# A change to a kernel

A Trainium2 kernel in raw Bass. Each change is traced through the code before it is run; then its result is given, and at the end why.

## The inputs

The reference program's inputs, by name, type and shape:

~~~text
x: float32 [50000, 256]
src: int32 [25000]
dst: int32 [25000]
edge_weight: float32 [25000]
L0_gnn_W1: float32 [256, 256]
L0_gnn_a_src1: float32 [4, 64]
L0_gnn_a_dst1: float32 [4, 64]
L0_gnn_b1: float32 [256]
L0_gnn_W2: float32 [256, 256]
L0_gnn_a_src2: float32 [4, 64]
L0_gnn_a_dst2: float32 [4, 64]
L0_gnn_b2: float32 [256]
L1_gnn_Wq: float32 [256, 256]
L1_gnn_Wk: float32 [256, 256]
L1_gnn_Wv: float32 [256, 256]
L2_gnn_W: float32 [256, 256]
L2_gnn_b: float32 [256]
L2_gnn_mag_w: float32 [1, 256]
L2_gnn_mag_b: float32 [1]
L2_gnn_attn_w: float32 [1, 512]
L3_gnn_W6: float32 [256, 256]
L3_gnn_b6: float32 [256]
L3_gnn_W7: float32 [256, 256]
L3_gnn_b7: float32 [256]
L3_gnn_Wp: float32 [256, 256]
L3_gnn_bp: float32 [256]
~~~

## The kernel

This version passes the check below. Parts that the changes do not touch are left out, as marked.

~~~python
import concourse.bass as bass
from concourse import mybir
from contextlib import ExitStack
F32 = mybir.dt.float32
I32 = mybir.dt.int32
ALU = mybir.AluOpType
ACT = mybir.ActivationFunctionType
AX = mybir.AxisListType
P = 128
D = 256
KB = D // P
UNROLL = 2
G = 4
CH = 7
# ... lines 15 to 19 left out
def hold(eng, sem, value, passed):
    base = 0
    if type(sem) is Running:
        sem, base = sem.sem, sem.base
    if type(value) is int:
        if value > 0:
            eng.wait_ge(sem, base + value)
    else:
        eng.wait_ge(sem, value + base)
        eng.sem_inc(passed, 1)
class Running:
    def __init__(self, sem):
        self.sem, self.base = sem, 0
class At:
    def __init__(self, n, turn, s):
        self.n, self.turn, self.s = n, turn, s
    def back(self, lag):
        return At(self.n - lag, self.turn + (self.s - lag) // UNROLL, (self.s - lag) % UNROLL)
# ... lines 38 to 43 left out
    def alive(self, count):
        return type(self.n) is not int or 0 <= self.n < count
def pipeline(eng, count, depth, body):
    lo = -(-(depth + 2) // UNROLL) * UNROLL
    turns = (count - 1 - lo) // UNROLL
    if turns < 1:
        lo, turns = 0, 0
    for n in range(lo):
        body(At(n, n // UNROLL, n % UNROLL))
    if turns:
        with eng.Fori(0, turns) as k:
            for s in range(UNROLL):
                body(At(k * UNROLL + (lo + s), k + lo // UNROLL, s))
    for n in range(lo + turns * UNROLL, count + depth):
        body(At(n, n // UNROLL, n % UNROLL))
# ... lines 59 to 61 left out
class Chain:
    def __init__(self, eng, sem):
        self.eng, self.sem, self.n = eng, sem, 0
# ... lines 65 to 83 left out
    V = nc.vector
# ... lines 85 to 103 left out
    V = nc.vector
# ... lines 105 to 123 left out
    V = nc.vector
# ... lines 125 to 136 left out
    V = nc.vector
# ... lines 138 to 148 left out
def gnn_program(nc, x, src, dst, edge_weight, W1, a_src1, a_dst1, b1, W2, a_src2, a_dst2, b2,
                Wq, Wk, Wv, WL, bL, mag_w, mag_b, attn_w, W6, b6, W7, b7, Wp, bp, out):
    N, E = x.shape[0], src.shape[0]
    NC = -(-E // (P * CH))
    T = NC * CH
    EP = T * P
# ... lines 155 to 157 left out
    OOB = N + 4096
    NG = T // G
    U = -(-N // (G * P))
    UPART = (N - (U - 1) * G * P) // G
    NCOL = G * U
    assert CQ <= P and NCOL <= 512 and N % G == 0 and T % G == 0
    def dram(name, shape):
        return nc.dram_tensor(name, shape, F32, kind="Internal").ap()
    F1 = dram("F1", (N, F1W))
    F2 = dram("F2", (N + EP, F2W))
# ... lines 168 to 174 stand in the diff
    DSTF = dram("DSTF", (T, P))
    CONT = dram("CONT", (T, P))
    ctx = ExitStack()
    with ctx:
        def sb(name, shape, dt=F32, on=ctx):
            return on.enter_context(nc.sbuf_tensor(name, shape, dt))
        ident = sb("ident", [P, P])
        last_row = sb("last_row", [P, P])
# ... lines 183 to 189 stand in the diff
        w_self = sb("w_self", [P, T, HQ])
        w1 = sb("w1", [P, KB, F2W])
# ... lines 192 to 203 left out
        rbp = sb("rbp", [P, D])
        gcn_const = sb("gcn_const", [P, D])
# ... lines 206 to 212 stand in the diff
        scattered_out = running("scattered")
        placed = ctx.enter_context(nc.semaphore("placed"))
# ... lines 215 to 231 left out
            def sb(self, name, shape, dt=F32):
                return sb(name + self.tag, shape, dt, self.st)
            def ps(self, name, shape, dt=F32):
                return self.st.enter_context(nc.psum_tensor(name + self.tag, shape, dt))
# ... lines 236 to 243 left out
        with Phase() as ph:
# ... lines 245 to 255 left out
            ps_t = ph.ps("ps_t", [P, 512])
# ... lines 257 to 262 left out
            with nc.Block() as block:
                def load_rows(eng, to, flat, n):
                    full, count = n // P, 0
# ... lines 266 to 271 left out
                    if n % P:
                        q = full % P
                        eng.dma_start(to[q:q + 1, full // P, 0:n % P],
                                      flat[full * P:n].rearrange("(a n) -> a n", a=1)).then_inc(s_ids, 16)
# ... lines 276 to 320 left out
                def _(pool):
# ... lines 322 to 332 left out
                    nc.gpsimd.affine_select(out=ident[:, :], in_=ident[:, :], compare_op=ALU.not_equal, fill=1.0,
                                            base=0, pattern=[[-1, P]], channel_multiplier=1).then_inc(s_id, 1)
# ... lines 335 to 372 left out
                def _(dve):
# ... lines 374 to 394 left out
                    dve.wait_ge(s_pe, 6)
# ... lines 396 to 403 stand in the diff
                    link(V.tensor_copy(relu_bt[:, :, :].rearrange("p a b -> p (a b)"), ps_t[:, 0:D]))
                    dve.sem_inc(s_v, 1)
                    dve.wait_ge(s_pe, 9)
                    link(V.tensor_tensor(gcn_const[:, :], ps_t[:, 256:512], rbp[:, :], ALU.add))
                    for w, a, b in ((w1, av[0], av[1]), (w2, av[2], av[3])):
                        for off, vec in ((D, a), (D + 4, b)):
                            for k in range(KB):
                                link(V.tensor_tensor(prod[:, k, :], w[:, k, 0:D], vec[:, :], ALU.mult))
                                link(V.tensor_reduce(w[:, k, off:off + 4],
                                                     prod[:, k, :].rearrange("p (h c) -> p h c", h=4),
                                                     axis=AX.X, op=ALU.add))
# ... lines 415 to 444 left out
        with Phase() as ph:
# ... lines 446 to 455 left out
            own_row = ph.sb("own_row", [NP_, NJ, PW], I32)
            edge_row = ph.sb("edge_row", [P, T, PW], I32)
# ... lines 458 to 460 left out
            t7_out = ph.sem("t7_out")
# ... lines 462 to 479 stand in the diff
                        .then_inc(s_iota, 1)
                    nc.gpsimd.iota(own_row[:, :, :], [[1, NJ], [0, PW]], base=0, channel_multiplier=NJ)\
                        .then_inc(s_iota, 1)
                    nc.gpsimd.iota(edge_row[:, :, :], [[P, T], [0, PW]], base=N, channel_multiplier=1)\
                        .then_inc(s_iota, 1)
                    bound = pool.to_reg(N - 1)
                    pool.wait_ge(s_iota, 3)
                    pool.wait_ge(place_out, 16)
                    for t in range(T):
                        nc.gpsimd.indirect_dma_start(
                            out=PLACE, in_=edge_row[:, t, :], in_offset=None,
# ... lines 491 to 494 left out
                def _(dve):
# ... lines 496 to 508 left out
                    def group(at):
                        hold(dve, hots_used, at.n - 1, ph.passed["dve"])
                        for t in range(G):
                            col = bass.ds(at.n * G + t, 1)
# ... lines 513 to 534 left out
        with Phase() as ph:
            xin = ph.sb("xin", [P, 2, G, D])
            xb = ph.sb("xb", [P, 2, G, D])
            x1 = ph.sb("x1", [P, 2, G, D])
# ... lines 539 to 547 left out
            sq = ph.sb("sq", [P, G, D])
            ho = ph.sb("ho", [P, 2, G, F2W])
            x3o = ph.sb("x3o", [P, 2, G, D])
            oo = ph.sb("oo", [P, 2, G, D])
# ... lines 552 to 554 left out
            rt, nm = ph.sb("rt", [P, 2, 3 * G]), ph.sb("nm", [P, 2, 2 * G])
            n2, em, th = ph.sb("n2", [P, G]), ph.sb("em", [P, G]), ph.sb("th", [P, G])
# ... lines 557 to 562 stand in the diff
            f1_out, f2_out, h2_out = ph.slots("f1_out", 2), ph.slots("f2_out", 2), ph.slots("h2_out", 2)
# ... lines 564 to 570 stand in the diff
                np_ = UPART if at.n == U - 1 else P
                return (table[at.n * G * P:at.n * G * P + G * np_, :].rearrange("(p r) w -> p (r w)", r=G), np_)
# ... lines 573 to 579 left out
            READ = {"b": s["f2_h"], "a": s["f1_h"], "c": s["hr_h"]}
# ... lines 581 to 593 left out
            with nc.Block() as block:
                @block.sync
                def _(sp):
                    ps = ph.passed["sp"]
                    def unit(at):
# ... lines 599 to 619 left out
                        if j.alive(U):
                            view, np_ = rows_of(HL, j)
                            hold(sp, s["ho"], j.n + 1, ps)
                            sp.dma_start(view, flat(ho, j.slot, np_)).then_inc(hl_out[j.slot], 16)
                            view, np_ = rows_of(X3, j)
                            hold(sp, s["x3"], j.n + 1, ps)
                            sp.dma_start(view, flat(x3o, j.slot, np_)).then_inc(x3_out[j.slot], 16)
                            view, np_ = rows_of(out, j)
                            hold(sp, s["oo"], j.n + 1, ps)
                            sp.dma_start(view, flat(oo, j.slot, np_)).then_inc(o_out[j.slot], 16)
                    pipeline(sp, U, 4, unit)
                    for group in (f1_out, f2_out, h2_out, hl_out, x3_out, o_out):
                        for k in range(2):
                            sp.wait_ge(group[k], 16 * ((U + 1 - k) // 2))
                @block.gpsimd
# ... lines 635 to 640 stand in the diff
                    cells = PLACE.rearrange("n (w a) -> (n w) a", a=1)
                    share = -(-T // U)
                    def find_places(n):
                        for t in range(n * share, min((n + 1) * share, T)):
                            for k in range(2):
                                nc.gpsimd.indirect_dma_start(
                                    out=place[:, t, k:k + 1], out_offset=None, in_=cells,
                                    in_offset=bass.IndirectOffsetOnAxis(ap=place_ix[:, t, k:k + 1], axis=0),
                                    bounds_check=bound, oob_is_err=False).then_inc(place_in, 16)
                    def unit(at):
                        j = at.back(4)
                        if j.alive(U):
                            hold(pool, s["x3"], j.n + 1, pp)
                            hold(pool, o_out[j.slot], 16 * j.use, pp)
                            nc.gpsimd.tensor_tensor(oo[:, j.slot, :, :], x3o[:, j.slot, :, :],
                                                    wide(gcn_const, D, G), ALU.add).then_inc(s["oo"], 1)
# ... lines 657 to 665 left out
                        if b.alive(U):
# ... lines 667 to 674 left out
                            last.then_inc(s["x1"], 1)
# ... lines 676 to 720 left out
                def _(act):
                    pa = ph.passed["act"]
                    act.wait_ge(s["pad"], 1)
                    nc.scalar.activation(warm[:, :], warm[:, :], ACT.Exp).then_inc(s["warm"], 1)
                    act.wait_ge(s["warm"], 1)
# ... lines 726 to 730 left out
                    def copy_f2(b, q):
                        hold(act, s["mmb_h"], b.n * 2 + (q + 1), pa)
                        nc.scalar.activation(f2o[:, b.slot, 2 * q:2 * q + 2, :], mm[PAIR["b", q]][:, :, 0:F2W],
                                             ACT.Copy).then_inc(s["f2_h"], 1)
                    def unit(at):
# ... lines 736 to 741 left out
                        if d.alive(U):
# ... lines 743 to 746 left out
                            nc.scalar.activation(em[:, :], em[:, :], ACT.Exp, scale=-1.0).then_inc(s["sq"], 1)
# ... lines 748 to 758 left out
                        for r in range(G):
                            if a.alive(U):
                                relu = nc.scalar.activation(h1[:, r, :], xin[:, a.slot, r, :], ACT.Relu,
                                                            bias=nm[:, at.slot, r:r + 1],
                                                            scale=rt[:, at.slot, r:r + 1])
                                if r % 2:
                                    relu.then_inc(s["h1_h"], 1)
                            if d.alive(U) and r == 1:
                                hold(act, s["unc"], d.n + 1, pa)
                                nc.scalar.activation(th[:, :], unc[:, :], ACT.Tanh).then_inc(s["tanh"], 1)
# ... lines 769 to 772 left out
                        if c.alive(U):
                            hold(act, h2_out[c.slot], 16 * c.use, pa)
                            for r in range(G):
                                last = nc.scalar.activation(h2[:, c.slot, r, :], x1[:, c.slot, r, :], ACT.Relu,
                                                            bias=nm[:, at.slot, G + r:G + r + 1],
                                                            scale=rt[:, at.slot, G + r:G + r + 1])
                            last.then_inc(s["h2"], 1)
                        if a.alive(U):
                            hold(act, f1_out[a.slot], 16 * a.use, pa)
                            hold(act, s["zm"], a.n - 1, pa)
                            for q in range(2):
                                hold(act, s["mma_h"], a.n * 2 + (q + 1), pa)
                                nc.scalar.activation(f1o[:, a.slot, 2 * q:2 * q + 2, 0:F2W],
                                                     mm[PAIR["a", q]][:, :, 0:F2W], ACT.Copy)\
                                    .then_inc(s["f1_h"], 1)
                        if c.alive(U):
                            copy_turned(at, "c", c, 2)
                        if d.alive(U):
                            hold(act, hl_out[d.slot], 16 * d.use, pa)
                            for r in range(G):
                                last = nc.scalar.activation(ho[:, d.slot, r, :], hr[:, r, :], ACT.Copy,
                                                            scale=fac[:, r:r + 1])
                            last.then_inc(s["ho"], 1)
                    pipeline(act, U, 3, unit)
                @block.vector
                def _(dve):
# ... lines 799 to 808 left out
                    def unit(at):
# ... lines 810 to 824 left out
                        if d.alive(U):
                            hold(dve, s["ho"], d.n, pv)
                            for q in range(2):
                                hold(dve, s["mmc_h"], d.n * 2 + (q + 1), pv)
                                V.tensor_tensor(hr[:, 2 * q:2 * q + 2, :], mm[PAIR["c", q]][:, :, 0:F2W],
                                                wide(rbl, F2W, 2), ALU.add).then_inc(s["hr_h"], 1)
                            hold(dve, s["hr_h"], d.n * 2 + 2, pv)
                            V.tensor_scalar(em[:, :], hr[:, :, 258], -87.0, None, ALU.max).then_inc(s["em"], 1)
# ... lines 833 to 840 left out
                        if a.alive(U) or c.alive(U):
                            V.scalar_tensor_tensor(nm[:, at.slot, :], mean[:, :], -0.5, rsq[:, 0:2 * G],
                                                   ALU.mult, ALU.mult).then_inc(s["stats"], 1)
                        steps = magnitude(nc, link, fac[:, :], em[:, :], rsq[:, 2 * G:3 * G], un[:, :], unc[:, :],
                                          n2[:, :])
                        if d.alive(U):
                            take(steps)
                            dve.sem_inc(s["unc"], 1)
# ... lines 849 to 853 left out
                            for r in range(G):
                                last = V.scalar_tensor_tensor(x3o[:, d.slot, r, :], hr[:, r, 0:D], ga[:, r:r + 1],
                                                              x1[:, d.slot, r, :], ALU.mult, ALU.add)
                            last.then_inc(s["x3"], 1)
                        if at.back(-1).alive(U):
                            x_stats(at.back(-1))
                        if b.alive(U):
                            hold(dve, s["x1"], b.n + 1, pv)
                            for r in range(G):
                                V.bn_stats(st[:, G + r, :], x1[:, b.slot, r, :])
                    pipeline(dve, U, 3, unit)
                    dve.wait_ge(place_in, 32 * T)
# ... lines 866 to 871 stand in the diff
            raw_s = sb(f"raw_s{Phase.count}", [P, T, width], on=gathered)
            raw_d = sb(f"raw_d{Phase.count}", [P, T, width], on=gathered)
            with Phase() as ph:
                got = ph.sb("got", [P, 2, CH, 2, width])
                got_in, taken = gathered_in[0], ph.sem("taken")
                view = table.rearrange("n (q w) -> (n q) w", w=width)
                with nc.Block() as block:
                    @block.gpsimd
                    def _(pool):
                        pp = ph.passed["pool"]
                        bound = pool.to_reg(table.shape[0] * piece - 1)
                        def chunk(at):
                            sl = at.slot
                            hold(pool, taken, at.n - 1, pp)
                            for r in range(CH):
                                tile = at.n * CH + r
                                for k, col in ((0, col_src), (1, col_dst)):
                                    nc.gpsimd.indirect_dma_start(
                                        out=got[:, sl, r, k, :], out_offset=None, in_=view,
                                        in_offset=bass.IndirectOffsetOnAxis(ap=index[:, tile, col:col + 1], axis=0),
# ... lines 892 to 906 left out
            with Phase() as ph:
# ... lines 908 to 926 left out
                with nc.Block() as block:
# ... lines 928 to 949 left out
                    def _(dve):
# ... lines 951 to 1004 left out
                        link(V.tensor_reduce(both_mx[:, :], eq[:, :, :].rearrange("p (k m) q -> p k (m q)", k=2),
                                             axis=AX.X, op=ALU.max))
# ... lines 1007 to 1023 left out
        class EdgePass(Phase):
            def __init__(self, width, gathers, table, scatters=False):
                self.width, self.gathers, self.out, self.scatters = width, gathers, table, scatters
            def __enter__(self):
# ... lines 1028 to 1035 left out
                self.warm = self.sb("warm", [P, 1])
# ... lines 1037 to 1040 left out
                self.done = {k: self.sem(k) for k in ("msg", "acc", "rows", "used", "put", "start",
                                                      "warm", "ch")}
                return self
            def step(self, *names):
                for k in names:
                    self.done[k] = self.sem(k)
            def start_pool(self, pool):
# ... lines 1048 to 1050 left out
                nc.gpsimd.memset(self.warm[:, :], 0.0).then_inc(self.done["start"], 1)
                pool.wait_ge(self.done["start"], 1)
            def start_act(self, act):
                act.wait_ge(self.done["start"], 1)
                nc.scalar.activation(self.warm[:, :], self.warm[:, :], ACT.Exp).then_inc(self.done["warm"], 1)
                act.wait_ge(self.done["warm"], 1)
            def control(self, sp, at):
                ps = self.passed["sp"]
                if type(at.n) is int and at.n == 0:
                    sp.wait_ge(self.done["start"], 1)
# ... lines 1061 to 1067 left out
            def gather(self, pool, at, k, bound, free, count):
                pp, (table, col) = self.passed["pool"], self.gathers[k]
                hold(pool, free, count, pp)
                for t in range(G):
                    tile = at.n * G + t
                    nc.gpsimd.indirect_dma_start(
                        out=self.got[k][:, at.slot, t, :], out_offset=None, in_=table,
                        in_offset=bass.IndirectOffsetOnAxis(ap=index[:, tile, col:col + 1], axis=0),
# ... lines 1076 to 1106 left out
            def select(self, dve, at):
                hold(dve, self.ctl_in[at.slot], 32 * (at.use + 1), self.passed["dve"])
                nc.vector.tensor_tensor(self.sel[:, at.slot, :, :],
                                        self.drow[:, at.slot, :].rearrange("p (t q) -> p t q", t=G),
                                        dst_col[:, bass.ds(at.n * G, G)].unsqueeze(2).to_broadcast([P, G, P]),
                                        ALU.is_equal).then_inc(self.done["msg"], 1)
            def accumulate(self, pe, at, t):
# ... lines 1114 to 1119 left out
                acc = self.acc[t % 2][:, 0:self.width]
# ... lines 1121 to 1125 left out
                nc.tensor.matmul(acc, self.carry[:, sl, t * P:(t + 1) * P], before, start=False,
                                 stop=True).then_inc(d["acc"], 1)
# ... lines 1128 to 1271 left out
        with EdgePass(D + HQ, [(F2, 7), (x, 1)], H2) as ph:
# ... lines 1273 to 1276 left out
            x1 = ph.sb("x1", [P, 2, G, D])
# ... lines 1278 to 1280 left out
            rt, nm = ph.sb("rt", [P, 2, G]), ph.sb("nm", [P, 2, G])
            fe_in, x1_out = ph.slots("fe_in", 2), ph.slots("x1_out", 2)
            with nc.Block() as block:
# ... lines 1284 to 1295 left out
                def _(sp):
                    ps = ph.passed["sp"]
                    def group(at):
# ... lines 1299 to 1304 left out
                        if j.alive(NG):
                            hold(sp, d["x1"], j.n + 1, ps)
                            sp.dma_start(edge_rows(XE1, j), x1[:, j.slot, :, :]).then_inc(x1_out[j.slot], 16)
# ... lines 1308 to 1315 left out
                def _(dve):
# ... lines 1317 to 1319 left out
                    def group(at):
# ... lines 1321 to 1324 left out
                        if b.alive(NG):
# ... lines 1326 to 1333 left out
                            V.tensor_tensor(x1[:, sl, :, :], o[:, :, :], ph.got[1][:, sl, :, :], ALU.add)\
                                .then_inc(d["x1"], 1)
# ... lines 1336 to 1342 left out
                            V.scalar_tensor_tensor(nm[:, sl, :], mean[:, :], -0.5, rt[:, sl, :],
                                                   ALU.mult, ALU.mult).then_inc(d["stats"], 1)
# ... lines 1345 to 1371 left out
        with EdgePass(D + NH, [(H2, 7), (H2, 8)], HL) as ph:
# ... lines 1373 to 1388 left out
            sq = ph.sb("sq", [P, G, D])
            em, n2, fac = ph.sb("em", [P, G]), ph.sb("n2", [P, G]), ph.sb("fac", [P, G])
            st, mean, dm = ph.sb("st", [P, G, 6]), ph.sb("mean", [P, G]), ph.sb("dm", [P, G])
            var, ra = ph.sb("var", [P, 2 * G]), ph.sb("ra", [P, 2 * G])
            rt, nm = ph.sb("rt", [P, 2, 2 * G]), ph.sb("nm", [P, 2, G])
# ... lines 1394 to 1399 left out
            with nc.Block() as block:
# ... lines 1401 to 1430 left out
                def _(pe):
                    pp = ph.passed["pe"]
                    def group(at):
# ... lines 1434 to 1437 left out
                        for t in range(G):
                            n = at.n * G + t
                            if at.alive(NG):
                                hold(pe, d["ht"], n, pp)
                                turn(nc, ph.got[0][:, at.slot, t, :], tp[:, 0:2, :])
                                turn(nc, ph.got[1][:, at.slot, t, :], tp[:, 2:4, :]).then_inc(d["tp"], 1)
# ... lines 1444 to 1462 left out
                def _(dve):
# ... lines 1464 to 1467 left out
                    def group(at):
# ... lines 1469 to 1478 left out
                        if f.alive(NG):
# ... lines 1480 to 1482 left out
                            V.tensor_scalar(em[:, :], hr[:, :, 258], -87.0, None, ALU.max).then_inc(d["hr"], 1)
# ... lines 1484 to 1516 left out
                        if v.alive(NG):
                            V.scalar_tensor_tensor(nm[:, v.slot, :], mean[:, :], -0.5, rsq[:, 0:G],
                                                   ALU.mult, ALU.mult).then_inc(d["stats"], 1)
# ... lines 1520 to 1528 left out
                def _(act):
                    pa = ph.passed["act"]
                    ph.start_act(act)
                    def group(at):
# ... lines 1533 to 1537 left out
                        for t in range(G):
# ... lines 1539 to 1563 left out
                            if f.alive(NG) and t == 0:
# ... lines 1565 to 1569 left out
                                last.then_inc(d["sq"], 1)
                            if v.alive(NG) and t == 2:
                                hold(act, d["stats"], v.n + 1, pa)
                                hold(act, d["tp3"], v.n * G - G, pa)
                                for r in range(G):
                                    last = nc.scalar.activation(h[:, v.slot, r, :], x2[:, v.slot, r, :], ACT.Relu,
                                                                bias=nm[:, v.slot, r:r + 1], scale=rt[:, v.slot, r:r + 1])
# ... lines 1577 to 1579 left out
        with EdgePass(D + 2, [(HL, 7)], X3) as ph:
# ... lines 1581 to 1585 left out
            sq = ph.sb("sq", [P, G, D])
            den, n2, th = ph.sb("den", [P, G]), ph.sb("n2", [P, 2, G]), ph.sb("th", [P, G])
            var, ra, rt = ph.sb("var", [P, G]), ph.sb("ra", [P, G]), ph.sb("rt", [P, G])
            un, unc = ph.sb("un", [P, G]), ph.sb("unc", [P, G])
            ga, gb, gc = ph.sb("ga", [P, G]), ph.sb("gb", [P, G]), ph.sb("gc", [P, G])
            he_in, xe_in = ph.slots("he_in", 2), ph.slots("xe_in", 2)
            with nc.Block() as block:
# ... lines 1593 to 1617 left out
                def _(dve):
# ... lines 1619 to 1621 left out
                    def group(at):
# ... lines 1623 to 1632 left out
                        if c.alive(NG):
# ... lines 1634 to 1637 left out
                            V.tensor_scalar(unc[:, :], un[:, :], 1e-15, None, ALU.max).then_inc(d["unc"], 1)
# ... lines 1639 to 1668 left out
                def _(act):
                    pa = ph.passed["act"]
                    ph.start_act(act)
                    def group(at):
# ... lines 1673 to 1675 left out
                        for t in range(G):
                            if at.alive(NG):
                                ph.take_rows(act, at, t)
                            if c.alive(NG) and t == 0:
                                hold(act, d["unc"], c.n + 1, pa)
                                nc.scalar.activation(th[:, :], unc[:, :], ACT.Tanh).then_inc(d["tanh"], 1)
                        if b.alive(NG):
                            hold(act, d["hc"], b.n + 1, pa)
                            hold(act, d["sq"], b.n, pa)
                            hold(act, d["unc"], b.n - 1, pa)
                            for t in range(G):
                                last = nc.scalar.activation(sq[:, t, :], hc[:, b.slot, t, :], ACT.Square,
                                                            accum_out=n2[:, b.slot, t:t + 1])
# ... lines 1689 to 1696 stand in the diff
                self.sel = self.sb("sel", [P, 2, G, P])
                self.mask = self.sb("mask", [P, 2, G, P])
# ... lines 1699 to 1705 stand in the diff
                self.done = {k: self.sem(k) for k in ("start", "sel", "acc", "agg", "put")}
                return self
            def step(self, *names):
                for k in names:
                    self.done[k] = self.sem(k)
            def control(self, sp, at):
                hold(sp, self.done["sel"], at.n - 1, self.passed["sp"])
                sp.dma_start(self.drow[:, at.slot, :], DSTF[bass.ds(at.n * G, G), :].rearrange("t p -> (t p)")
                             .partition_broadcast(P)).then_inc(self.ctl_in[at.slot], 16)
            def gather(self, pool, at, bound, free, count):
                hold(pool, free, count, self.passed["pool"])
                for t in range(G):
# ... lines 1718 to 1724 stand in the diff
            def select(self, dve, at):
                pv, sl, V = self.passed["dve"], at.slot, nc.vector
                hold(dve, self.ctl_in[sl], 16 * (at.use + 1), pv)
                hold(dve, self.done["acc"], at.n * G - G, pv)
                hold(dve, self.done["agg"], at.n * G - G, pv)
                drow = self.drow[:, sl, :].rearrange("p (t q) -> p t q", t=G)
                for t in range(G):
                    col = bass.ds(at.n * G + t, 1)
                    V.tensor_scalar(self.sel[:, sl, t, :], drow[:, t, :], dst_col[:, col], norm[:, col],
                                    ALU.is_equal, ALU.mult)
                V.tensor_tensor(self.mask[:, sl, :, :], drow,
                                dst_before[:, bass.ds(at.n * G, G)].unsqueeze(2).to_broadcast([P, G, P]),
                                ALU.is_equal).then_inc(self.done["sel"], 1)
            def accumulate(self, pe, at, t, values):
# ... lines 1739 to 1747 stand in the diff
                pv, sl, tile = self.passed["dve"], at.slot, at.n * G + t
                hold(dve, self.done["acc"], tile + 1, pv)
                hold(dve, self.done["agg"], tile, pv)
                for k in range(KB):
                    before = (self.agg[:, sl, k, t * P - 1:t * P] if t else
# ... lines 1753 to 1759 stand in the diff
                hold(eng, self.put_out[at.slot], each * at.use, passed)
            def __exit__(self, *err):
                for pair in (self.got_in, self.put_out) if self.scatters else (self.got_in,):
# ... lines 1763 to 1769 stand in the diff
            zt = ph.sb("zt", [P, 2, KB, G * P])
            st, mean, dm = ph.sb("st", [P, G, 6]), ph.sb("mean", [P, G]), ph.sb("dm", [P, G])
            var, ra = ph.sb("var", [P, G]), ph.sb("ra", [P, G])
            rt, nm = ph.sb("rt", [P, 2, G]), ph.sb("nm", [P, 2, G])
            m6 = [ph.ps(f"m6{k}", [P, G * P]) for k in range(KB)]
            m7 = [ph.ps(f"m7{k}", [P, 2, D]) for k in range(2)]
            with nc.Block() as block:
                @block.gpsimd
                def _(pool):
                    nc.gpsimd.memset(ph.agg[:, :, :, :], 0.0).then_inc(d["start"], 1)
                    bound = pool.to_reg(ph.table.shape[0] - 1)
                    def group(at):
                        ph.gather(pool, at, bound, d["h"], at.n - 1)
                    unrolled(pool, NG, 0, group)
# ... lines 1784 to 1796 stand in the diff
                def _(dve):
                    link = Chain(dve, d["ch"])
                    pv = ph.passed["dve"]
                    V = nc.vector
# ... lines 1801 to 1813 stand in the diff
                            hold(dve, d["h"], at.n - 1, pv)
                            for t in range(G):
                                last = V.bn_stats(st[:, t, :], ph.got[:, sl, t, :])
                            link(last)
                            take(layernorm_stats(nc, link, st, mean[:, :], dm[:, :], var[:, :]))
# ... lines 1819 to 1830 stand in the diff
                                    hold(pe, d["h"], b.n + 1, pp)
                                ph.accumulate(pe, b, t, h)
                            if c.alive(NG):
                                o, k = divmod(t, KB)
                                if t == 0:
                                    hold(pe, d["agg"], (c.n + 1) * G, pp)
                                if k == 0:
                                    hold(pe, d["zt"], c.n * KB + (o - 1), pp)
                                last = nc.tensor.matmul(m6[o][:, :], w6[:, k, o * P:(o + 1) * P],
                                                        ph.agg[:, c.slot, k, :], start=(k == 0), stop=(k == KB - 1))
                                if k == KB - 1:
                                    last.then_inc(d["m6"], 1)
                            if e.alive(NG):
                                if t == 0:
                                    hold(pe, d["zt"], (e.n + 1) * KB, pp)
                                if t % 2 == 0:
                                    hold(pe, d["put"], e.n * 2 + (t // 2 - 1), pp)
# ... lines 1848 to 1859 stand in the diff
                            ph.free_put(act, e, pa)
                        for o in range(KB):
                            if c.alive(NG):
                                hold(act, d["m6"], c.n * KB + (o + 1), pa)
                                nc.scalar.activation(zt[:, c.slot, o, :], m6[o][:, :], ACT.Relu,
                                                     bias=b6_col[:, o:o + 1]).then_inc(d["zt"], 1)
                            if e.alive(NG):
# ... lines 1867 to 1882 stand in the diff
            xb = ph.sb("xb", [P, G, D])
            yt = ph.sb("yt", [P, 2, KB, G * P])
            mm = [ph.ps(f"mm{k}", [P, 2, D]) for k in range(2)]
            e_in = ph.slots("e_in", 2)
            with nc.Block() as block:
                @block.gpsimd
                def _(pool):
                    nc.gpsimd.memset(ph.agg[:, :, :, :], 0.0).then_inc(d["start"], 1)
                    bound = pool.to_reg(ph.table.shape[0] - 1)
                    last_node = pool.to_reg(N - 1)
# ... lines 1893 to 1910 left out
                def _(sp):
                    def group(at):
# ... lines 1913 to 1915 left out
                        if c.alive(NG):
                            hold(sp, d["xb"], c.n - 1, ph.passed["sp"])
                            sp.dma_start(xe[:, c.slot, :, :], edge_rows(X3, c)).then_inc(e_in[c.slot], 16)
# ... lines 1919 to 1965 left out
                def _(act):
                    pa = ph.passed["act"]
                    def group(at):
# ... lines 1969 to 1971 left out
                        for o in range(KB):
                            nc.scalar.activation(yt[:, c.slot, o, :], ph.agg[:, c.slot, o, :], ACT.Relu,
                                                 bias=b7_col[:, o:o + 1]).then_inc(d["yt"], 1)
# ... lines 1975 to 1994 left out
~~~

## The check

Each version is built for the chip and then run in the instruction-level simulator with its race detector on. The run must end, and the outputs must be finite and agree with the reference within bounds. A version can fail by a data race, a semaphore race, a deadlock, NaN or inf, wrong values, a read of memory that it has not written, or a refusal by the build. The simulator fills memory that was never written with NaN and refuses most reads of bytes that still belong to an earlier tile. The race detector takes semaphore waits and drains, with what follows from them, as order. Queue order serves between TensorE's matmuls and transposes, except in the row-tile case below; on another engine it does not order a compute instruction's write after an earlier compute instruction's read, whatever the distance. It also counts as data races, when nothing orders them, two engines on one PSUM bank and 32-partition quadrant, reads included; two matmuls from different row tiles of one tiling mode into one bank and quadrant; and two Pool instructions in which different Q7 cores both read or both write the same 16 partitions, the cores being counted from each operand's start partition. A wait on an engine's compute instruction covers its earlier compute instructions. Most reads of SBUF or PSUM bytes last written under another tensor's name are refused, padding included.

## Change 1, to the kernel above

~~~diff
--- before.py
+++ after.py
@@ -168,7 +168,7 @@
     H2 = dram("H2", (N + EP, D))
     HL = dram("HL", (N + EP, F2W))
     X3 = dram("X3", (N + EP, D))
-    T7 = dram("T7", (N + EP, D))
+    T7 = dram("T7", (P + EP, D))
     XE1 = dram("XE1", (EP, D))
     XE2 = dram("XE2", (EP, D))
     PLACE = nc.dram_tensor("PLACE", (N, PW), I32, kind="Internal").ap()
@@ -183,7 +183,7 @@
         dst_col = sb("dst_col", [P, T])
         ew = sb("ew", [P, T])
         norm = sb("norm", [P, T])
-        index = sb("index", [P, T, 9], I32)
+        index = sb("index", [P, T, 10], I32)
         place_ix = sb("place_ix", [P, T, 2], I32)
         place = sb("place", [P, T, 2], I32)
         w_edge = sb("w_edge", [P, T, HQ])
@@ -206,7 +206,7 @@
         b6_col = sb("b6_col", [P, KB])
         b7_col = sb("b7_col", [P, KB])
         dst_before = sb("dst_before", [P, T])
-        t7_const = sb("t7_const", [P, 4, D])
+        t7_const = sb("t7_const", [P, D])
         def running(name):
             return [Running(ctx.enter_context(nc.semaphore(f"{name}{i}"))) for i in range(2)]
         gathered_in = [running("gathered_a"), running("gathered_b")]
@@ -396,8 +396,7 @@
                     link(V.tensor_copy(relu_bt[:, :, :].rearrange("p a b -> p (a b)"), ps_t[:, 0:D]))
                     dve.sem_inc(s_v, 1)
                     dve.wait_ge(s_pe, 7)
-                    for r in range(4):
-                        link(V.tensor_copy(t7_const[:, r, :], ps_t[:, 256:512]))
+                    link(V.tensor_copy(t7_const[:, :], ps_t[:, 256:512]))
                     link(V.tensor_scalar(relu_b[:, :], rb7[:, :], 0.0, None, ALU.max))
                     dve.sem_inc(s_v, 1)
                     dve.wait_ge(s_pe, 8)
@@ -462,18 +461,11 @@
             with nc.Block() as block:
                 @block.sync
                 def _(sp):
-                    full = N // (G * P)
-                    rest = N - full * G * P
                     sp.wait_ge(s_iota, 3)
                     sp.dma_start(PLACE.rearrange("(p j) w -> p (j w)", p=NP_),
                                  own_row[:, :, :].rearrange("p j w -> p (j w)")).then_inc(place_out, 16)
-                    with sp.Fori(0, full) as k:
-                        sp.dma_start(T7[bass.ds(k * (G * P), G * P), :].rearrange("(p r) w -> p (r w)", r=G),
-                                     t7_const[:, :, :].rearrange("p r w -> p (r w)")).then_inc(t7_out, 16)
-                    if rest:
-                        sp.dma_start(T7[full * G * P:N, :].rearrange("(p r) w -> p (r w)", r=G),
-                                     t7_const[0:rest // G, :, :].rearrange("p r w -> p (r w)")).then_inc(t7_out, 16)
-                    sp.wait_ge(t7_out, 16 * (full + (1 if rest else 0)))
+                    sp.dma_start(T7[0:P, :], t7_const[:, :]).then_inc(t7_out, 16)
+                    sp.wait_ge(t7_out, 16)
                 @block.gpsimd
                 def _(pool):
                     nc.gpsimd.iota(iota_i[:, :], [[1, iota_i.shape[1]]], base=0, channel_multiplier=0)\
@@ -557,6 +549,7 @@
             fac, un, unc = ph.sb("fac", [P, G]), ph.sb("un", [P, G]), ph.sb("unc", [P, G])
             ga, gb, gc = ph.sb("ga", [P, G]), ph.sb("gb", [P, G]), ph.sb("gc", [P, G])
             warm = ph.sb("warm", [P, 1])
+            low_i, low_f = ph.sb("low_i", [P, 1], I32), ph.sb("low_f", [P, 1])
             tp = [ph.ps(f"tp{k}", [P, 4, P]) for k in range(2)]
             mm = [ph.ps(f"mm{k}", [P, 2, 512]) for k in range(3)]
             x_in = ph.slots("x_in", 2)
@@ -564,7 +557,7 @@
             hl_out, x3_out, o_out = ph.slots("hl_out", 2), ph.slots("x3_out", 2), ph.slots("o_out", 2)
             s = {k: ph.sem(k) for k in (
                 "ch", "xb", "deg", "stats", "h1_h", "h2", "zm", "exp", "g", "tp_h", "t_h", "mma_h", "mmb_h", "mmc_h",
-                "f1_h", "f2_h", "hr_h", "em", "sq", "x1", "unc", "tanh", "x3", "ho", "oo", "warm", "pad")}
+                "f1_h", "f2_h", "hr_h", "em", "sq", "x1", "unc", "tanh", "x3", "ho", "oo", "warm", "pad", "low")}
             def rows_of(table, at):
                 if type(at.n) is not int:
                     return table[bass.ds(at.n * (G * P), G * P), :].rearrange("(p r) w -> p (r w)", r=G), P
@@ -635,6 +628,7 @@
                 def _(pool):
                     pp = ph.passed["pool"]
                     nc.gpsimd.memset(f1o[:, :, :, :], 0.0)
+                    nc.gpsimd.iota(low_i[:, :], [[1, 1]], base=N - P, channel_multiplier=1)
                     nc.gpsimd.memset(warm[:, :], 0.0).then_inc(s["pad"], 1)
                     pool.wait_ge(s["pad"], 1)
                     bound = pool.to_reg(N * PW - 1)
@@ -866,6 +860,10 @@
                     for k in range(2):
                         V.tensor_copy(index[:, :, 7 + k], place[:, :, k])
                         V.tensor_scalar(index[:, :, 5 + k], place[:, :, k], 33.0, 32.0, ALU.mult, ALU.add)
+                    dve.wait_ge(s["pad"], 1)
+                    V.tensor_copy(low_f[:, :], low_i[:, :]).then_inc(s["low"], 1)
+                    dve.wait_ge(s["low"], 1)
+                    V.tensor_scalar(index[:, :, 9], place[:, :, 0], low_f[:, 0:1], float(P - N), ALU.max, ALU.add)
         deg_stack.close()
         def softmax_weights(table, piece, width, col_src, col_dst, scores, first=False):
             gathered = ExitStack()
@@ -1689,8 +1687,8 @@
                             last.then_inc(d["sq"], 1)
                     pipeline(act, NG, 2, group)
         class TurnedPass(Phase):
-            def __init__(self, table, out, scatters=False):
-                self.table, self.out, self.scatters = table, out, scatters
+            def __init__(self, table, col, out, scatters=False):
+                self.table, self.col, self.out, self.scatters = table, col, out, scatters
             def __enter__(self):
                 Phase.__enter__(self)
                 self.drow = self.sb("drow", [P, 2, G * P])
@@ -1699,7 +1697,7 @@
                 self.agg = self.sb("agg", [P, 2, KB, G * P])
                 self.got = self.sb("got", [P, 2, G, D])
                 self.put = self.sb("put", [P, 2, G, D])
-                self.acc = [self.ps(f"acc{k}", [P, KB, 256]) for k in range(2)]
+                self.acc = [self.ps(f"acc{k}", [P, G, KB, P]) for k in range(2)]
                 self.got_in = gathered_in[0]
                 self.put_out = scattered_out if self.scatters else self.slots("put_out", 2)
                 self.ctl_in = self.slots("ctl_in", 2)
@@ -1718,7 +1716,7 @@
                     tile = at.n * G + t
                     nc.gpsimd.indirect_dma_start(
                         out=self.got[:, at.slot, t, :], out_offset=None, in_=self.table,
-                        in_offset=bass.IndirectOffsetOnAxis(ap=index[:, tile, 7:8], axis=0),
+                        in_offset=bass.IndirectOffsetOnAxis(ap=index[:, tile, self.col:self.col + 1], axis=0),
                         bounds_check=bound, oob_is_err=False).then_inc(self.got_in[at.slot].sem, 16)
             def gathered(self, eng, at, passed):
                 hold(eng, self.got_in[at.slot], 16 * G * (at.use + 1), passed)
@@ -1739,9 +1737,9 @@
                 pp, sl, tile = self.passed["pe"], at.slot, at.n * G + t
                 if t == 0:
                     hold(pe, self.done["sel"], at.n + 1, pp)
-                hold(pe, self.done["agg"], tile - 1, pp)
+                    hold(pe, self.done["agg"], at.n * G - G, pp)
                 for k in range(KB):
-                    last = nc.tensor.matmul(self.acc[t % 2][:, k, 0:P], values[:, sl, t, k * P:(k + 1) * P],
+                    last = nc.tensor.matmul(self.acc[sl][:, t, k, :], values[:, sl, t, k * P:(k + 1) * P],
                                             self.sel[:, sl, t, :], start=True, stop=True)
                 last.then_inc(self.done["acc"], 1)
             def carry_on(self, dve, at, t):
@@ -1753,7 +1751,7 @@
                               self.agg[:, 1 - sl, k, G * P - 1:G * P])
                     last = nc.vector.scalar_tensor_tensor(self.agg[:, sl, k, t * P:(t + 1) * P],
                                                           self.mask[:, sl, t, :], before,
-                                                          self.acc[t % 2][:, k, 0:P], ALU.mult, ALU.add)
+                                                          self.acc[sl][:, t, k, :], ALU.mult, ALU.add)
                 last.then_inc(self.done["agg"], 1)
             def free_put(self, eng, at, passed):
                 each = 16 * G if self.scatters else 16
@@ -1763,7 +1761,7 @@
                     for k in range(2):
                         pair[k].base += 16 * G * ((NG + 1 - k) // 2)
                 return Phase.__exit__(self, *err)
-        with TurnedPass(X3, T7) as ph:
+        with TurnedPass(X3, 7, T7) as ph:
             ph.step("stats", "h", "m6", "zt", "m7", "ch")
             d = ph.done
             h = ph.sb("h", [P, 2, G, D])
@@ -1784,13 +1782,13 @@
                 @block.sync
                 def _(sp):
                     def group(at):
-                        j = at.back(4)
+                        j = at.back(5)
                         if at.alive(NG):
                             ph.control(sp, at)
                         if j.alive(NG):
                             hold(sp, d["put"], (j.n + 1) * 2, ph.passed["sp"])
                             sp.dma_start(edge_rows(T7, j), ph.put[:, j.slot, :, :]).then_inc(ph.put_out[j.slot], 16)
-                    pipeline(sp, NG, 4, group)
+                    pipeline(sp, NG, 5, group)
                     for k in range(2):
                         sp.wait_ge(ph.put_out[k], 16 * ((NG + 1 - k) // 2))
                 @block.vector
@@ -1801,13 +1799,7 @@
                     dve.wait_ge(d["start"], 1)
                     def group(at):
                         link.restart()
-                        b = at.back(1)
-                        if at.alive(NG):
-                            ph.select(dve, at)
-                        if b.alive(NG):
-                            hold(dve, d["m6"], b.n * KB - KB, pv)
-                            for t in range(G):
-                                ph.carry_on(dve, b, t)
+                        b = at.back(2)
                         if at.alive(NG):
                             sl = at.slot
                             ph.gathered(dve, at, pv)
@@ -1819,12 +1811,18 @@
                             take(rsqrt(nc, link, rt[:, sl, :], var[:, :], ra[:, :]))
                             V.scalar_tensor_tensor(nm[:, sl, :], mean[:, :], -0.5, rt[:, sl, :],
                                                    ALU.mult, ALU.mult).then_inc(d["stats"], 1)
-                    pipeline(dve, NG, 1, group)
+                        if b.alive(NG):
+                            hold(dve, d["m6"], b.n * KB - KB, pv)
+                            for t in range(G):
+                                ph.carry_on(dve, b, t)
+                        if at.alive(NG):
+                            ph.select(dve, at)
+                    pipeline(dve, NG, 2, group)
                 @block.tensor
                 def _(pe):
                     pp = ph.passed["pe"]
                     def group(at):
-                        b, c, e = at.back(1), at.back(2), at.back(3)
+                        b, c, e = at.back(1), at.back(3), at.back(4)
                         for t in range(G):
                             if b.alive(NG):
                                 if t == 0:
@@ -1848,12 +1846,20 @@
                                 last = product(m7[t // 2][:, t % 2, :], zt[:, e.slot, :, t * P:(t + 1) * P], w7)
                                 if t % 2:
                                     last.then_inc(d["m7"], 1)
-                    pipeline(pe, NG, 3, group)
+                    pipeline(pe, NG, 4, group)
                 @block.scalar
                 def _(act):
                     pa = ph.passed["act"]
                     def group(at):
-                        c, e = at.back(2), at.back(3)
+                        c, e = at.back(3), at.back(4)
+                        if at.alive(NG):
+                            sl = at.slot
+                            hold(act, d["stats"], at.n + 1, pa)
+                            hold(act, d["acc"], at.n * G - G, pa)
+                            for r in range(G):
+                                last = nc.scalar.activation(h[:, sl, r, :], ph.got[:, sl, r, :], ACT.Relu,
+                                                            bias=nm[:, sl, r:r + 1], scale=rt[:, sl, r:r + 1])
+                            last.then_inc(d["h"], 1)
                         if c.alive(NG):
                             hold(act, d["m7"], c.n * 2 - 2, pa)
                         if e.alive(NG):
@@ -1867,16 +1873,8 @@
                                 hold(act, d["m7"], e.n * 2 + (o + 1), pa)
                                 nc.scalar.activation(ph.put[:, e.slot, 2 * o:2 * o + 2, :], m7[o][:, :, :],
                                                      ACT.Copy).then_inc(d["put"], 1)
-                        if at.alive(NG):
-                            sl = at.slot
-                            hold(act, d["stats"], at.n + 1, pa)
-                            hold(act, d["acc"], at.n * G - G, pa)
-                            for r in range(G):
-                                last = nc.scalar.activation(h[:, sl, r, :], ph.got[:, sl, r, :], ACT.Relu,
-                                                            bias=nm[:, sl, r:r + 1], scale=rt[:, sl, r:r + 1])
-                            last.then_inc(d["h"], 1)
-                    pipeline(act, NG, 3, group)
-        with TurnedPass(T7, out, scatters=True) as ph:
+                    pipeline(act, NG, 4, group)
+        with TurnedPass(T7, 9, out, scatters=True) as ph:
             ph.step("yt", "mm", "xb")
             d = ph.done
             xe = ph.sb("xe", [P, 2, G, D])
~~~

### Trace

1. The hunks, in order.
- `T7` shrinks from `N + EP` rows to `P + EP` rows.
- `index` gains column 9.
- `t7_const` becomes `[P, D]`, written by one copy from `ps_t[:, 256:512]`.
- The fill of `T7` becomes one DMA to rows `0:P`; `t7_out` is awaited at 16.
- New `low_i`, `low_f`, semaphore `low`; a Pool `iota` writes `low_i`.
- DVE copies `low_i` to `low_f` and writes `index[:, :, 9]`.
- `TurnedPass` takes `col`; `acc` becomes `[P, G, KB, P]` fp32, indexed by slot; the `agg` wait in `accumulate` moves under `t == 0`.
- First `TurnedPass`: lags change on SP (5), DVE (2), PE (1, 3, 4), ACT (3, 4); the blocks of DVE and ACT are reordered.
- Second `TurnedPass` gathers `T7` through column 9.

2. PSUM space. Old `acc[k]` is 2 × 256 × 4 = 2048 B, one bank. New `acc[k]` is 4 × 2 × 128 × 4 = 4096 B, two banks, so four banks for both. `m6` is 2 × (512 × 4 B), two banks; `m7` is 2 × (2 × 256 × 4 B), two banks. The total is 4 + 2 + 2 = 8 banks, 16384 B, exactly what a partition holds. The second pass prints `acc` and `mm`, 4 + 2 = 6 banks. Each matmul output is 512 B at offset `t*1024 + k*512`, inside one bank. All have `start=True, stop=True`, so clearing written-bits harms no open sum.

3. Banks inside `acc[sl]`. Tiles t = 0, 1 lie in the first bank, t = 2, 3 in the second. PE writes tile t and then `last.then_inc(self.done["acc"], 1)`, one increment per tile. For PE's writes, DVE in `carry_on` still waits only `hold(dve, self.done["acc"], tile + 1, pv)`. That wait fitted the old layout, where `acc[t % 2]` put neighbouring tiles in different banks. The Trainium skill, "PSUM — Partial Sum Buffer", states that a different address in the same bank and quadrant still collides. The question is whether some other wait puts PE's write of tile t + 1 before DVE's read of tile t.

4. First pass, DVE trip n, `b = at.back(2)`. Before `carry_on(n-2)` stand `gathered(n)`, `hold(dve, d["h"], at.n - 1)`, the `m6` wait, and, from trip n − 1, `select(n-1)` with `hold(dve, self.done["acc"], at.n * G - G, pv)`. That wait is `acc >= 4(n-1) - 4 = 4(n-2)`, which covers group n − 3 only. `select(n)`, with `acc >= 4n - 4`, would cover group n − 2, but it now stands after `carry_on(n-2)`.

5. The indirect chains. `h >= n - 1` means ACT finished `h(n-2)`, which waited `acc >= 4(n-2) - 4`: group n − 4. `gathered(n)` follows Pool's `hold(pool, free, count)` with `d["h"], at.n - 1`, the same event. `hold(dve, d["m6"], b.n * KB - KB)` is `m6 >= 2(n-3)`: group n − 4's `m6`, done on PE trip n − 1, where `b = n - 2` and `c = n - 4`. On that trip the loop runs `accumulate(b, t)` and then the `m6` matmul for the same t, and the second `m6` increment comes at t = 3. It therefore follows all four accumulates of group n − 2. For `b.n >= 2` the `m6` wait covers the whole group: with `b.n = 2`, `m6 >= 2` is `c.n = 0`, PE trip 3, whose `b` is 2. Middle trips and the drain trips are closed by that line.

6. The first two groups. For `b.n = 0` the value is `0*2 - 2 = -2`; for `b.n = 1` it is 0. `lo = 4` for depth 2, so trips 2 and 3 have integer n, and `hold` emits nothing unless `value > 0`.
- Trip 2, group 0: `gathered(2)` rests on `h >= 1`, and `h(0)` waited `acc >= -4`, nothing. `select(1)` waited `acc >= 0`, nothing. DVE reads `acc[0][:, 0, k, :]` after `acc >= 1` alone.
- PE, trip 1, writes `acc[0][:, 1, k, :]` with no wait at t = 1, since both holds in `accumulate` sit under `t == 0`. Same bank, all 128 partitions, and no semaphore chain between the write and the read in either direction.
- Trip 3, group 1: `h >= 2` gives `h(1)`, which waited `acc >= 0`; `select(2)` gives `acc >= 4`, group 0 only. Tile 4 is read after `acc >= 5` while tile 5's write into the same bank of `acc[1]` is unordered.
The same holds for t = 2 against t = 3. This is a PE write and a DVE read on one bank and quadrant without order.

7. Reuse of `acc[sl]`. PE waits `agg >= 4n - 4` before group n: all of `carry_on(n-2)` is done, and that was the last reader of this slot. Closed by the moved hold.

8. Does the schedule advance? DVE trip 0: stats(0), select(0). ACT `h(0)` needs `stats >= 1`. PE trip 1 needs `h >= 1`, `sel >= 1`. DVE trip 2 needs gather 2, hence `h >= 1`. PE trip 3 needs `h(2)`, `sel(2)`, `agg >= 4`, all made by DVE trip 2 and ACT trip 2. ACT trip 3 does `h(3)` after `acc >= 8` and stats(3), then waits `m6(0)` from PE trip 3. DVE trip 4 waits `m6 >= 2`, from PE trip 3. No cycle forms before the accesses of step 6.

9. New index column. `low_f[p] = N - P + p`; the op gives `max(place, N-P+p) + (P - N)`. An edge row `N + e` maps to `P + e`; a node row below N maps into `0..P-1`, the constant rows filled from `t7_const`. `low_i` is written by the `iota` before the memset that increments `pad`; DVE waits `pad >= 1`, which covers the earlier Pool instruction. `low_f` is guarded by `low`. The pointer scalar is fp32 `[P, 1]` in SBUF. `place` is covered by `dve.wait_ge(place_in, 32 * T)`.

10. Store rows of `T7`. `edge_rows(T7, j)` is not printed and the diff does not change it; whether its offset follows the table's shape cannot be read. It executes only after `put` of group 0, later than step 6.

11. Second pass. Its DVE and PE bodies are left out; it shares `accumulate` and `carry_on`, and it runs after the first pass.

12. Weighing. The build fits in eight banks and the earlier phases' new accesses are closed. The first fault met is that of step 6: for groups 0 and 1 the `m6` wait is empty, and only `acc >= tile + 1` guards a bank that PE writes again for tile + 1. The missing order is the same on every schedule, so it ranks above the unseen store offset. The forecast is a data race, a PSUM bank conflict between PE and DVE on `acc0`.

Verdict before the run: it fails with a data race (chance of passing: 10 in 100).

### Result

The version failed with a data race.

~~~text
PsumBankConflict: PSUM bank conflict (core 0): DVE READ(acc0_14) and the earlier PE WRITE(acc0_14) both use PSUM bank 0, partitions 0-31, and nothing orders them: the earlier instruction is PE instruction #9893 and engine DVE is only synchronized with PE instructions through #9891.
Prior Instruction I-17393 :  PE Matmult out=[dt.float32@acc0_14_set+384:[[1024, 128], [1, 128]]] in=[dt.float32@sel_14_set+128:[[1024, 128], [1, 128]], dt.float32@h_14_set+384:[[2048, 128], [1, 128]]] start_tensor_calc=True stop_tensor_calc=True tile_size=(128, 128) tile_position=(0, 0)  update:S[acc_14]++1
Current Instruction I-16904 : DVE TensorScalarPtr wait:S[acc_14]>=1 out=[dt.float32@agg_14_set:[[2048, 128], [1, 128]]] in=[dt.float32@mask_14_set:[[1024, 128], [1, 128]], dt.float32@agg_14_set+1535:[[2048, 128], [1, 1]], dt.float32@acc0_14_set:[[1024, 128], [1, 128]]] op0=AluOpType.mult reverse0=False op1=AluOpType.add reverse1=False apply_transpose=False is_tensor_scalar_addr=False is_scalar_tensor_tensor=True is_tensor_tensor_scan=False negate_second_output=False 
~~~

## Trying a fix

Step 6 found this fault. The read of `acc0_14` is `carry_on(0)` at t = 0 after `acc_14` >= 1; the earlier write, at offset 384, is tile 1, k = 1, in the same bank. The repair must await both tiles of a bank before its first read, in the shared method, so both passes get it.

~~~diff
--- before.py
+++ after.py
@@ -1745,5 +1745,5 @@
             def carry_on(self, dve, at, t):
                 pv, sl, tile = self.passed["dve"], at.slot, at.n * G + t
-                hold(dve, self.done["acc"], tile + 1, pv)
+                hold(dve, self.done["acc"], tile + (2 - t % 2), pv)
                 hold(dve, self.done["agg"], tile, pv)
                 for k in range(KB):
~~~

At t = 0 the wait becomes `acc` >= tile + 2, so PE has finished both tiles of the bank before DVE reads either; t = 2 does the same for the second bank. Reuse of the slot stays behind the `agg` wait. In the first pass PE reaches tile t + 1 without needing this `carry_on`. The second pass, with unseen DVE and PE bodies, could deadlock only if its PE trip waits there between paired tiles. The unseen row offset for `T7` remains a smaller risk. Chance of passing: 84 in 100.

The patched version passed the check.

The run confirms the pair wait for this check; the patched version was not run on a chip. It cures the fault: before either read, both writes to a bank are awaited. Only the overlap inside a bank is given up, in the first pass for groups 0 and 1 alone, since from group 2 on the `m6` wait already covers the whole group; the other bank stays free for PE, and at odd t the wait repeats what the even t has covered. That "both passes get it" rests partly on left-out lines, since the second pass's call of `carry_on` is not printed.

## Why change 1 failed

Two engines on one PSUM bank and quadrant need an order even at different addresses; the rule comes from the message and the Trainium skill, "PSUM — Partial Sum Buffer". Before the change, `acc[t % 2]` put neighbouring tiles in different banks, and `agg >= tile - 1` guarded the reuse of each. A chip would be harmed whenever the accesses overlap: that page gives status 1004 and wrong reads (not run).

The trace in hindsight. Step 6 decided it, with step 3's bank layout. The build accepted step 2's PSUM total. Step 10 (`edge_rows`) and step 11 (second pass) rested on left-out lines. The patched version leaves the `T7` store as it stood, so step 10's doubt hid no fault that the check sees; the second pass, whose DVE and PE bodies are not printed, also passed with the repaired `carry_on` in its class.

To carry over. When a change repacks per-tile PSUM outputs so that several tiles share a 2 KiB bank, check that every write into that bank, on the partition quadrants that the reader touches, is either covered by the reader's wait or held back until the read is done, not only the write of the reader's own tile. Run the first trips by hand, where lagged waits come out zero or negative and are not emitted.
